# First layer norm split into separate statistics, rstd and normalise stages, with per-chunk dependency tokens for the projections and a re-ordered start-up schedule

A Trainium2 kernel in raw Bass for eight cores, reviewed for correctness before it was run.

## The reference

~~~python
import numpy as np
import jax
import jax.numpy as jnp
def _softmax(x, axis=-1):
    return jax.nn.softmax(x, axis=axis)
def _gelu(x):
    return jax.nn.gelu(x, approximate=True)
def _silu(x):
    return jax.nn.silu(x)
def _sigmoid(x):
    return jax.nn.sigmoid(x)
def _layernorm(x, axis=-1, eps=1e-5):
    m = jnp.mean(x, axis=axis, keepdims=True)
    v = jnp.var(x, axis=axis, keepdims=True)
    return (x - m) / jnp.sqrt(v + eps)
def _scatter_add(tgt, idx, src, axis=0):
    return tgt.at[idx].add(src)
def _segment_sum(src, seg, n):
    return jax.ops.segment_sum(src, seg, n)
kernel_name = 'mk_seq_postln_d1_jaxref_2048_bb01e1'
def setup_inputs(seed: int = 0):
    np.random.seed(seed)
    _w = jnp.asarray
    def _L0_attn_setup():
        import jax, jax.numpy as jnp
        import numpy as np
        D_MODEL = 2048
        N_HEADS = 16
        HEAD_DIM = D_MODEL // N_HEADS
        WINDOW = 256
        G = 16
        LN_EPS = 1e-05
        def _sparse_mask(T, dtype=jnp.float32):
            i = jnp.arange(T)[:, None]
            j = jnp.arange(T)[None, :]
            band = (j <= i) & (j >= i - WINDOW + 1)
            neg = jnp.array(-jnp.inf, dtype)
            mask = jnp.full((G + T, G + T), neg, dtype)
            mask = mask.at[:G, :].set(0.0)
            mask = mask.at[:, :G].set(0.0)
            mask = mask.at[G:, G:].set(jnp.where(band, jnp.array(0.0, dtype), neg))
            return mask
        key = jax.random.key(seed)
        ks = jax.random.split(key, 6)
        B, T, D = (2, 2048, D_MODEL)
        s = 1.0 / np.sqrt(D)
        return {'x': jax.random.normal(ks[0], (B, T, D), jnp.float32), 'global_tokens': jax.random.normal(ks[1], (1, G, D), jnp.float32) * 0.02, 'ln_scale': jnp.ones((D,), jnp.float32), 'ln_bias': jnp.zeros((D,), jnp.float32), 'Wq': jax.random.normal(ks[2], (D, D), jnp.float32) * s, 'Wk': jax.random.normal(ks[3], (D, D), jnp.float32) * s, 'Wv': jax.random.normal(ks[4], (D, D), jnp.float32) * s, 'Wo': jax.random.normal(ks[5], (D, D), jnp.float32) * s}
    _L0_attn_in = _L0_attn_setup()
    def _L0_ffn_setup():
        import jax, jax.numpy as jnp
        import numpy as np
        DIM = 2048
        HID = 5632
        ZERO_POINT = 128.0
        def _qlinear(x, wq, scale):
            W = (wq.astype(jnp.float32) - ZERO_POINT) * scale[:, None]
            return jnp.einsum('bsd,hd->bsh', x, W)
        key = jax.random.key(seed)
        ks = jax.random.split(key, 7)
        B, S = (4, 2048)
        sg = jax.random.uniform(ks[1], (HID,)) * (0.02 / np.sqrt(DIM)) + 0.0001
        su = jax.random.uniform(ks[3], (HID,)) * (0.02 / np.sqrt(DIM)) + 0.0001
        sd = jax.random.uniform(ks[5], (DIM,)) * (0.02 / np.sqrt(HID)) + 0.0001
        return {'x': jax.random.normal(ks[0], (B, S, DIM), dtype=jnp.float32), 'wq_gate': jax.random.randint(ks[2], (HID, DIM), 0, 256, dtype=jnp.int32), 's_gate': sg, 'wq_up': jax.random.randint(ks[4], (HID, DIM), 0, 256, dtype=jnp.int32), 's_up': su, 'wq_down': jax.random.randint(ks[6], (DIM, HID), 0, 256, dtype=jnp.int32), 's_down': sd}
    _L0_ffn_in = _L0_ffn_setup()
    _d = {
        "L0_attn_x": _L0_attn_in["x"],
        "L0_attn_global_tokens": _L0_attn_in["global_tokens"],
        "L0_attn_ln_scale": _L0_attn_in["ln_scale"],
        "L0_attn_ln_bias": _L0_attn_in["ln_bias"],
        "L0_attn_Wq": _L0_attn_in["Wq"],
        "L0_attn_Wk": _L0_attn_in["Wk"],
        "L0_attn_Wv": _L0_attn_in["Wv"],
        "L0_attn_Wo": _L0_attn_in["Wo"],
        "L0_ffn_wq_gate": _L0_ffn_in["wq_gate"],
        "L0_ffn_s_gate": _L0_ffn_in["s_gate"],
        "L0_ffn_wq_up": _L0_ffn_in["wq_up"],
        "L0_ffn_s_up": _L0_ffn_in["s_up"],
        "L0_ffn_wq_down": _L0_ffn_in["wq_down"],
        "L0_ffn_s_down": _L0_ffn_in["s_down"],
    }
    _x0 = _d["L0_attn_x"]
    _d["L0_attn_x"] = jax.random.normal(jax.random.fold_in(jax.random.key(seed), 1), (8, 2048, 2048), dtype=_x0.dtype)
    del _x0
    return _d
def reference(L0_attn_x, L0_attn_global_tokens, L0_attn_ln_scale, L0_attn_ln_bias, L0_attn_Wq, L0_attn_Wk, L0_attn_Wv, L0_attn_Wo, L0_ffn_wq_gate, L0_ffn_s_gate, L0_ffn_wq_up, L0_ffn_s_up, L0_ffn_wq_down, L0_ffn_s_down):
    def _L0_attn_ref(x, global_tokens, ln_scale, ln_bias, Wq, Wk, Wv, Wo):
        import jax, jax.numpy as jnp
        import numpy as np
        D_MODEL = 2048
        N_HEADS = 16
        HEAD_DIM = D_MODEL // N_HEADS
        WINDOW = 256
        G = 16
        LN_EPS = 1e-05
        def _sparse_mask(T, dtype=jnp.float32):
            i = jnp.arange(T)[:, None]
            j = jnp.arange(T)[None, :]
            band = (j <= i) & (j >= i - WINDOW + 1)
            neg = jnp.array(-jnp.inf, dtype)
            mask = jnp.full((G + T, G + T), neg, dtype)
            mask = mask.at[:G, :].set(0.0)
            mask = mask.at[:, :G].set(0.0)
            mask = mask.at[G:, G:].set(jnp.where(band, jnp.array(0.0, dtype), neg))
            return mask
        B, T, D = x.shape
        residual = x
        mu = jnp.mean(x, axis=-1, keepdims=True)
        var = jnp.mean(jnp.square(x - mu), axis=-1, keepdims=True)
        xn = (x - mu) * jax.lax.rsqrt(var + LN_EPS) * ln_scale + ln_bias
        g = jnp.broadcast_to(global_tokens, (B, G, D))
        xg = jnp.concatenate([g, xn], axis=1)
        def proj(W):
            return (xg @ W.T).reshape(B, G + T, N_HEADS, HEAD_DIM)
        Q, K, V = (proj(Wq), proj(Wk), proj(Wv))
        scale = HEAD_DIM ** (-0.5)
        scores = jnp.einsum('bqhd,bkhd->bhqk', Q, K) * scale
        scores = scores + _sparse_mask(T, scores.dtype)[None, None]
        attn = jax.nn.softmax(scores, axis=-1)
        out = jnp.einsum('bhqk,bkhd->bqhd', attn, V).reshape(B, G + T, D)
        out = out[:, G:] @ Wo.T
        return out + residual
    def _L0_ffn_ref(x, wq_gate, s_gate, wq_up, s_up, wq_down, s_down):
        import jax, jax.numpy as jnp
        import numpy as np
        DIM = 2048
        HID = 5632
        ZERO_POINT = 128.0
        def _qlinear(x, wq, scale):
            W = (wq.astype(jnp.float32) - ZERO_POINT) * scale[:, None]
            return jnp.einsum('bsd,hd->bsh', x, W)
        gate = _qlinear(x, wq_gate, s_gate)
        gate = jax.nn.silu(gate)
        up = _qlinear(x, wq_up, s_up)
        return _qlinear(gate * up, wq_down, s_down)
    x = L0_attn_x
    x = _layernorm(x + _L0_attn_ref(x, L0_attn_global_tokens, L0_attn_ln_scale, L0_attn_ln_bias, L0_attn_Wq, L0_attn_Wk, L0_attn_Wv, L0_attn_Wo), axis=-1)
    x = _layernorm(x + _L0_ffn_ref(x, L0_ffn_wq_gate, L0_ffn_s_gate, L0_ffn_wq_up, L0_ffn_s_up, L0_ffn_wq_down, L0_ffn_s_down), axis=-1)
    return x
~~~

## The kernel before

This version passed the check below.

Parts that the change does not touch are left out, as marked.

~~~python
import numpy as np
import ml_dtypes
import concourse.bass as bass
import concourse.mybir as mybir
from concourse.bass_utils import run_bass_kernel_spmd
F32 = mybir.dt.float32
BF16 = mybir.dt.bfloat16
I32 = mybir.dt.int32
I16 = mybir.dt.int16
AX = mybir.AxisListType
AF = mybir.ActivationFunctionType
ALU = mybir.AluOpType
bfdt = ml_dtypes.bfloat16
D = 2048
T = 2048
NH = 16
HD = 128
G = 16
HID = 5632
NHB = HID // 128
NCK = NHB // 4
WIN = 256
NT = T // 128
NB = T // 512
ND = D // 128
EPS = 1e-5
QSCALE = float(HD) ** -0.5
NEG = -1.0e30
KB = 1024
SW = 400
class Sem:
    def __init__(self, nc, name):
        self.g = nc.semaphore(name)
# ... lines 34 to 38 left out
class Queues:
    def __init__(self, done):
        self.done = done
        self.q = {w: [] for w in ("pe", "dve", "act", "sp", "pool")}
        self.seen = {}
    def _need(self, who, toks):
        need = []
        for tk in toks:
            if tk is not None and tk[1] > self.seen.get((who, tk[0]), 0):
                self.seen[(who, tk[0])] = tk[1]
                need.append(tk)
        return need
    def op(self, who, fn, *toks, inc=True):
        need = self._need(who, toks)
        sem = self.done[who] if inc else None
        if sem is not None:
            sem.n += 1
        self.q[who].append((need, fn, sem, 1))
        return (sem, sem.n) if sem is not None else None
    def dma(self, who, sem, out, in_, *toks):
        need = self._need(who, toks)
        sem.n += 16
        self.q[who].append((need, lambda e: e.dma_start(out=out, in_=in_), sem, 16))
        return (sem, sem.n)
    def wait(self, who, *toks):
        self.q[who].append((self._need(who, toks), None, None, 0))
    def emit(self, blk):
        for who, put in (("pe", blk.tensor), ("dve", blk.vector), ("act", blk.scalar),
                         ("sp", blk.sync), ("pool", blk.gpsimd)):
            def body(e, items=self.q[who]):
                for need, fn, sem, k in items:
                    for s, n in need:
# ... lines 71 to 76 left out
def build_nc():
    nc = bass.Bass("TRN2", target_bir_lowering=False)
    x_in = nc.dram_tensor("x", [T, D], F32, kind="ExternalInput").ap()
    g_in = nc.dram_tensor("g", [128, ND * G], F32, kind="ExternalInput").ap()
    lnp_in = nc.dram_tensor("lnp", [128, 2 * ND], F32, kind="ExternalInput").ap()
    wq_in = nc.dram_tensor("wq", [NH, 128, D], F32, kind="ExternalInput").ap()
    wk_in = nc.dram_tensor("wk", [NH, 128, D], F32, kind="ExternalInput").ap()
    wv_in = nc.dram_tensor("wv", [NH // 2, 128, ND * 256], F32, kind="ExternalInput").ap()
    wo_in = nc.dram_tensor("wo", [4, 128, ND * 512], F32, kind="ExternalInput").ap()
    wg_in = nc.dram_tensor("wg", [NHB, 128, D], I32, kind="ExternalInput").ap()
    wu_in = nc.dram_tensor("wu", [NHB, 128, D], I32, kind="ExternalInput").ap()
    wd_in = nc.dram_tensor("wd", [4, NCK, 128, 2048], I32, kind="ExternalInput").ap()
    sg_in = nc.dram_tensor("sgv", [128, NHB], F32, kind="ExternalInput").ap()
    su_in = nc.dram_tensor("suv", [128, NHB], F32, kind="ExternalInput").ap()
    sd_in = nc.dram_tensor("sdv", [128, D], F32, kind="ExternalInput").ap()
    id_in = nc.dram_tensor("ident", [128, 128], BF16, kind="ExternalInput").ap()
    mk_in = nc.dram_tensor("mask", [128, 256], F32, kind="ExternalInput").ap()
    ms_in = nc.dram_tensor("msplit", [128, 256], BF16, kind="ExternalInput").ap()
    out_dram = nc.dram_tensor("out", [T, D], F32, kind="ExternalOutput").ap()
    r2_dram = nc.dram_tensor("r2sp", [T, D], F32, kind="Internal").ap()
    ao_dram = nc.dram_tensor("aosp", [NH, 128, T], BF16, kind="Internal").ap()
    v2_dram = nc.dram_tensor("v2sp", [4, 8, 128, 512], F32, kind="Internal").ap()
# ... lines 99 to 118 left out
    Q = Queues({"pe": Sem(nc, "s_pe"), "dve": Sem(nc, "s_dve"), "act": Sem(nc, "s_act"),
# ... lines 120 to 123 left out
    def sba(name, cols, dt):
        return outer.enter_context(nc.sbuf_tensor(name, [128, cols], dt))
# ... lines 126 to 129 left out
    sut = sba("sutt", NHB, F32)
    epsv = sba("epsvt", 1, F32)
    smt = sba("smt", 8 * 32, F32)
    pb = [outer.enter_context(nc.psum_tensor("pb%d" % i, [128, 512], F32)) for i in range(8)]
# ... lines 134 to 144 left out
    kb = [at("kbt%d" % i, T, BF16, GU + (20 - 16 * i) * KB) for i in range(2)]
    vb = [at("vbt%d" % i, NT * 256, BF16, (WD, GU + 8 * KB)[i]) for i in range(2)]
    A0 = HM + 80 * KB
    sm = [at("smx%d" % i, SW, F32, A0 + 1600 * i) for i in range(3)]
    pt = [at("ptt%d" % i, 512, BF16, A0 + 4800 + 1024 * i) for i in range(3)]
    A1 = TP
    pn = [at("pnt%d" % i, 256, BF16, A1 + 512 * i) for i in range(3)]
    pg = [at("pgt%d" % i, 128, BF16, A1 + 1536 + 256 * i) for i in range(2)]
    zg = at("zgt", 256, BF16, A1 + 2048)
    msplit = at("msplitt", 256, BF16, A1 + 2560)
    aostg = [at("aostg%d" % i, 512, BF16, A1 + 3072 + 1024 * i) for i in range(2)]
    vg = [[at("vgt%d" % (4 * i + k), 256, BF16, A1 + 8192 + 512 * (4 * i + k)) for k in range(4)]
          for i in range(2)]
    kg = [at("kgt%d" % i, G, BF16, A1 + 6144 + 64 * i) for i in range(2)]
    rsum = [at("rsumt%d" % i, 4, F32, A1 + 6272 + 32 * i) for i in range(3)]
    mask = at("maskt", 256, F32, A1 + 6400)
    g_fm = at("g_fmt", ND * G, BF16, A1 + 7424)
    xn2 = [at("xn2t%d" % p, ND * 1024, BF16, X2 + 32 * KB * p) for p in range(2)]
    hmid = at("hmidt", NHB * 1024, BF16, HM)
    woT = at("woTt", 4 * ND * 512, BF16, HM)
    aob = [at("aobt%d" % i, NH * 256, BF16, o) for i, o in enumerate(
        (HM + 64 * KB, HM + 72 * KB, X2 + 56 * KB, HM + 80 * KB))]
    gut = [(at("wgt%d" % i, D, BF16, GU + 8 * KB * i),
            at("wut%d" % i, D, BF16, GU + 8 * KB * i + 4 * KB)) for i in range(3)]
    n2t = [at("n2t%d" % i, D, BF16, SD + 4 * KB * i) for i in range(2)]
    wdt = [at("wdt%d" % i, D, BF16, WD + 4 * KB * i) for i in range(4)]
    wdt += [at("wdx%d" % i, D, BF16, GU + 4 * KB * i) for i in range(6)]
    v1t = [at("v1t%d" % i, D, F32, WD + 8 * KB * i) for i in range(2)]
    silt = [at("silt%d" % i, 512, F32, TP + 2 * KB * i) for i in range(2)]
    sd_bc = at("sd_bct", D, F32, SD)
    v2st = [at("v2st%d" % i, 512, F32, X2 + 2 * KB * i) for i in range(8)]
    v2at = [at("v2at%d" % i, D, F32, X2 + 8 * KB * i) for i in range(2)]
    r2at = [at("r2at%d" % i, D, F32, X2 + 16 * KB + 8 * KB * i) for i in range(2)]
    v2bt = [at("v2bt%d" % i, D, F32, X2 + 8 * KB * i) for i in range(8)]
    def stat_slot(i):
        o = i * 32
        return dict(st=smt[:, o:o + 24], ag=smt[:, o + 24:o + 26], mean=smt[:, o + 24:o + 25],
                    var=smt[:, o + 25:o + 26], sq=smt[:, o + 26:o + 27],
                    rstd=smt[:, o + 27:o + 28], blk=lambda k: smt[:, o + 6 * k:o + 6 * k + 6])
    def rstd_of(sl, *toks):
        t1 = op("dve", lambda e: e.bn_aggr(sl["ag"], sl["st"]), *toks)
        t2 = op("act", lambda e: e.activation(sl["sq"], sl["var"], AF.Sqrt,
                                              bias=epsv[:, 0:1]), t1)
        return op("dve", lambda e: e.reciprocal(sl["rstd"], sl["sq"]), t2)
    def rstd_exp_ln(sl, *toks):
        t1 = op("dve", lambda e: e.bn_aggr(sl["ag"], sl["st"]), *toks)
        t2 = op("act", lambda e: e.activation(sl["sq"], sl["var"], AF.Ln, bias=epsv[:, 0:1]), t1,
                t_eps)
        return op("act", lambda e: e.activation(sl["rstd"], sl["sq"], AF.Exp, scale=-0.5), t2)
    t_id = dma("act", s_c[0], ident[:, :], id_in[:, :])
    t_ln = dma("act", s_c[1], lnp[:, :], lnp_in[:, :])
    t_eps = op("dve", lambda e: e.memset(epsv[:, :], EPS))
    op("act", lambda e: e.activation(stat_slot(7)["sq"], epsv[:, 0:1], AF.Ln), t_eps)
    for b in pg + pt + vg[0] + vg[1] + [zg]:
        t_zero = op("dve", lambda e, b=b: e.memset(b[:, :], 0.0))
    t_x1 = {}
    t_n1 = {}
    t_n1free = {}
    t_wqk = {}
    t_wqkfree = {}
    t_wv = {}
    t_wvfree = {}
    def xslot(tt):
        return tt if tt < 6 else (tt - 6) % 4
    def load_x1(tt, *toks):
        t_x1[tt] = dma("sp", s_x[xslot(tt)], xt[xslot(tt)][:, :],
                       x_in[tt * 128:(tt + 1) * 128, :],
                       t_n1[tt - 6 if tt < 10 else tt - 4] if tt >= 6 else None, *toks)
    def wslot(h, q):
        return 2 * (h % 2) + q
    def load_wqk(h, *toks):
        for q, src in ((0, wk_in), (1, wq_in)):
            s = wslot(h, q)
            t_wqk[(h, q)] = dma("pool", s_wqk[s], wqk[s][:, :], src[h],
                                t_wqkfree.get((h - 2, q)), *toks)
    def load_wv(j, *toks):
        t_wv[j] = dma("pool", s_wv, wvt[:, :], wv_in[j], t_wvfree.get(j - 1), *toks)
    for tt in range(4):
        load_x1(tt)
    load_wv(0, t_x1[2])
    t_g = dma("pool", s_g, g_fm[:, :], g_in[:, :])
    load_wqk(0)
    load_x1(4, t_wv[0])
    load_x1(5)
    t_mask = dma("sp", s_c[2], mask[:, :], mk_in[:, :])
    t_msplit = dma("sp", s_c[4], msplit[:, :], ms_in[:, :])
    bfree = {}
    t_rstd1 = {}
    def ln1_stats(tt):
        sl = stat_slot(tt % 4)
        for e4 in range(4):
            t1 = op("dve", lambda e, e4=e4: e.bn_stats(
                sl["blk"](e4), xt[xslot(tt)][:, e4 * 512:(e4 + 1) * 512]), t_x1[tt])
        t_rstd1[tt] = rstd_exp_ln(sl, t1)
    def ln1_norm(tt):
        sl = stat_slot(tt % 4)
        t_n1[tt] = op("dve", lambda e: e.tensor_scalar(
            n1[tt % 8][:, :], xt[xslot(tt)][:, :], sl["mean"], sl["rstd"], ALU.subtract, ALU.mult),
            t_rstd1[tt], t_n1free.get(tt - 8))
        for nx in (tt + 6, tt + 4):
            if nx < NT and (nx < 10) == (nx == tt + 6):
                load_x1(nx)
    t_xn = {}
    trb = {k: pb[k][:, :].bitcast(BF16) for k in (2, 3, 4, 5, 6, 7)}
    def transposed(tiles, banks, mid=None):
        n = len(tiles)
        per = 4 // n
        w = n * 128
        for g in range(ND // per):
            k, who = banks[g % len(banks)]
            def f(e, g=g, k=k):
                for m in range(per):
                    for i, tt in enumerate(tiles):
                        c = g * per + m
                        o = (m * n + i) * 128
                        ins = e.transpose(trb[k][:, o:o + 128],
                                          n1[tt % 8][:, c * 128:(c + 1) * 128], ident[:, :])
                return ins
            t1 = op("pe", f, t_id, *[t_n1[tt] for tt in tiles], bfree.get(k))
            for tt in tiles:
                t_n1free[tt] = t1
            for m in range(per):
                c = g * per + m
                dst = xnfm[:, c * T + tiles[0] * 128:c * T + tiles[0] * 128 + w]
                src = trb[k][:, m * w:(m + 1) * w]
                if who == "act":
                    t2 = op("act", lambda e, c=c, dst=dst, src=src: e.activation(
                        dst, src, AF.Identity, scale=lnw[:, c:c + 1], bias=lnb[:, c:c + 1]),
                        t1, t_ln)
                else:
                    t2 = op("dve", lambda e, c=c, dst=dst, src=src: e.tensor_scalar(
                        dst, src, lnw[:, c:c + 1], lnb[:, c:c + 1], ALU.mult, ALU.add), t1, t_ln)
                if mid is not None and c == mid[0]:
                    mid[1]()
            bfree[k] = t2
            for tt in tiles:
                t_xn.setdefault(tt, {})[who] = t2
            yield 4
    t_kq = {}
    t_kg = {}
    t_v = {}
    t_vg = {}
    t_s = {}
    t_pv = {}
    npj = [0]
    def pj_bank():
        npj[0] += 1
        return (0, 1)[npj[0] % 2]
    def proj_kq(h, q, b, pair=None):
        w = wqk[wslot(h, q)]
        bank = pj_bank()
        dst = (kb, qb)[q][h % 2]
        c0, n = (b * 512, 512) if pair is None else (b * 512 + pair * 256, 256)
        toks = [t for i in range(c0 // 128, (c0 + n) // 128) for t in t_xn[i].values()]
        for dc in range(ND):
            t1 = op("pe", lambda e, dc=dc: e.matmul(
                pb[bank][:, 0:n], w[:, dc * 128:(dc + 1) * 128],
                xnfm[:, dc * T + c0:dc * T + c0 + n],
                start=(dc == 0), stop=(dc == ND - 1)),
                t_wqk[(h, q)], *toks, bfree.get(bank), inc=(dc == ND - 1))
            if dc < ND - 1:
                yield n // 256
        t_wqkfree[(h, q)] = t1
        bfree[bank] = t_kq[(h, q, b)] = op("act", lambda e: e.activation(
            dst[:, c0:c0 + n], pb[bank][:, 0:n], AF.Copy,
            scale=QSCALE if q else 1.0), t1, t_s.get((h - 2, NT - 1)))
        yield n // 256
    def spare_bank():
        n = nstep[0] - 2
        return pj_bank() if n < 16 else 7 - 2 * (n // 4 % 2)
    def proj_kg(h):
        w = wqk[wslot(h, 0)]
        bank = spare_bank()
        def f(e):
            for dc in range(ND):
                ins = e.matmul(pb[bank][:, 0:G], w[:, dc * 128:(dc + 1) * 128],
                               g_fm[:, dc * G:(dc + 1) * G], start=(dc == 0), stop=(dc == ND - 1))
            return ins
        t1 = op("pe", f, t_wqk[(h, 0)], t_g, bfree.get(bank))
        bfree[bank] = t_kg[h] = op("act", lambda e: e.copy(kg[h % 2][:, :], pb[bank][:, 0:G]),
                                   t1, t_s.get((h - 2, NT - 1)))
        yield 2
    def proj_v(j, tt, who):
        bank = pj_bank()
        dst = vb[j % 2]
        for dc in range(ND):
            t1 = op("pe", lambda e, dc=dc: e.matmul(
                pb[bank][:, 0:256], xnfm[:, dc * T + tt * 128:dc * T + (tt + 1) * 128],
                wvt[:, dc * 256:(dc + 1) * 256], start=(dc == 0), stop=(dc == ND - 1)),
                t_wv[j], *t_xn[tt].values(), bfree.get(bank), inc=(dc == ND - 1))
            if dc < ND - 1:
                yield 1
        t_wvfree[j] = t1
        out = dst[:, tt * 256:(tt + 1) * 256]
        if who == "act":
            t2 = op("act", lambda e: e.copy(out, pb[bank][:, 0:256]), t1, t_n1[4] if j == 1 else None,
                    t_pv.get((2 * j - 3, NT - 1)))
        else:
            t2 = op("dve", lambda e: e.tensor_copy(out, pb[bank][:, 0:256]), t1,
                    t_n1[4] if j == 1 else None,
                    t_pv.get((2 * j - 3, NT - 1)))
        bfree[bank] = t_v[(j, tt)] = t2
        yield 1
    t_vgz = {}
    def proj_vg(j):
        bank = spare_bank()
        def f(e):
            for i in range(2):
                for dc in range(ND):
                    ins = e.matmul(pb[bank][:, i * G:(i + 1) * G],
                                   wvt[:, dc * 256 + i * 128:dc * 256 + (i + 1) * 128],
                                   g_fm[:, dc * G:(dc + 1) * G], start=(dc == 0), stop=(dc == ND - 1))
            return ins
        t1 = op("pe", f, t_wv[j], t_g, bfree.get(bank))
        t_wvfree[j] = t1
        z = zg[:, :].rearrange("p (i u k) -> p i u k", i=2, u=4)
        for u in range(4):
            t2 = op("act", lambda e, u=u: e.copy(
                z[:, :, u, 0:G], pb[bank][:, 0:2 * G].rearrange("p (i k) -> p i k", i=2)),
                t1, t_zero, t_vg.get(j - 1))
        bfree[bank] = t_vgz[j] = t2
        yield 4
    def turn_vg(j):
        n = nstep[0] - 2
        bank = 7 if n < 16 else 7 - 2 * (n // 4 % 2)
        dst = pb[bank][:, :].bitcast(BF16)
        def f(e):
            for i in range(2):
# ... lines 373 to 376 left out
        for u in range(4):
            t2 = op("act", lambda e, u=u: e.copy(
                vg[j % 2][u][32 * u:32 * u + G, :], dst[32 * u:32 * u + G, 0:256]),
                t1, t_zero, t_pv.get((2 * j - 3, NT - 1)))
        bfree[bank] = t_vg[j] = t2
        yield 1
    t_exp = {}
    t_p = {}
# ... lines 385 to 390 left out
    def u_scores(u):
# ... lines 392 to 403 left out
        if t >= 2:
            t2 = op("dve", lambda e: e.copy_predicated(
                own, mask[:, 0:128].bitcast(I32), pb[bank][:, 0:128]), t1, t_mask)
        else:
            t2 = op("dve", lambda e: e.tensor_tensor(own, own, mask[:, 128:256], ALU.add),
                    t1, t_mask)
        t3 = op("dve", lambda e: e.tensor_reduce(r[:, 0:1], pb[bank][:, lo:SW], AX.X, ALU.max,
                                                 negate=True), t2, t_exp.get(u - 3))
        bfree[bank] = t_exp[u] = op("act", lambda e: e.activation(
            s[:, lo:SW], pb[bank][:, lo:SW], AF.Exp, bias=r[:, 0:1], scale=1.0,
            accum_out=r[:, 1:2]), t3, t_p.get(u - 3))
    def u_norm(u):
# ... lines 416 to 425 left out
    def u_trans(u):
# ... lines 427 to 443 left out
        if t > 0:
            t1 = op("act", lambda e: e.copy(p[:, 256:end + 128], trb[k][:, 128:end]), t1, free)
        bfree[k] = t_pt[u] = t1
    def u_pv(u):
# ... lines 448 to 494 left out
        draw(stream, weight / 3)
    nstep = [0]
    def chain(*gens):
        for g in gens:
            for w in g:
                yield w
    def weave(main, side, every):
        have = 0
        for w in main:
            have += w
            yield w
            if have >= every:
                have -= every
                x = next(side, None)
                if x is not None:
                    yield x
        for x in side:
            yield x
    def kq(h, b):
        return chain(proj_kq(h, 0, b), proj_kq(h, 1, b))
    def vt(j, tiles, who):
        return chain(*[proj_v(j, tt, who) for tt in tiles])
    BIG = 1 << 30
    AA = ((6, "act"), (7, "act"))
    AD = ((6, "act"), (7, "dve"))
    def run(*gens):
        draw(chain(*gens), BIG)
    def ln1_next():
        tt = lnq[0]
        lnq[0] += 1
        if tt + 1 < NT:
            ln1_stats(tt + 1)
        ln1_norm(tt)
    def S(tt):
        if tt < NT:
            ln1_stats(tt)
        return
        yield
    def N(tt):
        if tt < NT:
            ln1_norm(tt)
        return
        yield
    def SN(*tiles):
        return chain(*[g for tt in tiles for g in (S(tt + 1), N(tt))])
    def tr(*tiles, banks=AA):
        return transposed(list(tiles), banks)
    def V(*tiles):
        return vt(0, tiles, "act")
    def P(h, q, b):
        return proj_kq(h, q, b)
    def tr0(tt):
        b = [2 + (4 * tt + i) % 6 for i in range(4)]
        return transposed([tt], list(zip(b, ("act", "act", "dve", "act"))),
                          (5, lambda: ln1_stats(tt + 1)) if tt < 3 else None)
    run(S(0), N(0))
    run(tr0(0), N(1))
    run(tr0(1), N(2))
    run(tr0(2), N(3), V(0, 1))
    run(tr0(3), V(2), proj_vg(0), S(4), V(3), N(4))
    load_wqk(1, t_x1[5])
    run(P(0, 0, 0), S(5), proj_kg(0), turn_vg(0), N(5), P(0, 1, 0), S(6))
    st = chain(tr(4, 5), N(6), S(7), V(4, 5), N(7), S(8))
    for t in range(4):
        step((0, t), st, 16)
    run(st)
    run(weave(chain(N(8), S(9), proj_kg(1), P(1, 0, 0), N(9), S(10), P(1, 1, 0)), tr(6, 7), 8))
    run(weave(chain(N(10), S(11), P(0, 0, 1), N(11), S(12), P(0, 1, 1), N(12), S(13), V(6, 7), P(1, 0, 1), N(13), S(14),
                    P(1, 1, 1)), chain(tr(8, 9), tr(10, 11)), 10))
    run(weave(chain(N(14), S(15), V(8, 9), P(0, 0, 2), N(15), P(0, 1, 2), V(10, 11), P(1, 0, 2), P(1, 1, 2)),
              chain(tr(12, 13), tr(14, 15)), 12))
    st = chain(V(12, 13), P(0, 0, 3), V(14, 15), P(0, 1, 3), kq(1, 3))
    draw(st, 12)
    for t in range(4, 16):
        step((0, t), st, 15)
    draw(st, BIG)
    t_xt_done = t_n1[NT - 1]
    t_n1_done = t_n1free[NT - 1]
    t_wo = [None] * 4
    def load_wo(i):
        sl, ch = i // 4, i % 4
        c0 = ch * ND * 128
        t_wo[sl] = dma("pool", s_wos[sl],
                       woT[:, sl * ND * 512 + c0:sl * ND * 512 + c0 + ND * 128],
                       wo_in[sl][:, c0:c0 + ND * 128], t_xt_done, t_n1_done)
    load_wqk(2)
    load_wv(1)
    load_wqk(3)
    AOB = (0, 1, 2, 3, 0, 1, 3, 0)
    t_aob = {}
    t_aofree = {}
    t_x = {}
    t_r2 = {}
    def load_aob(b):
        t_aob[b] = dma("sp", s_aob[AOB[b]],
                       aob[AOB[b]][:, :].rearrange("p (h k) -> p h k", h=NH),
                       ao_dram[:, :, b * 256:(b + 1) * 256].rearrange("h p k -> p h k"),
                       *[t_aofree[i] for i in range(b) if AOB[i] == AOB[b]], t_ao[4 * (NH - 1) + b // 2],
                       (t_proj_done if b else t_wqkfree[(NH - 2, 1)]),
                       *(t_attn if AOB[b] == 3 else ()))
    def load_x(tt):
        t_x[tt] = dma("sp", s_xr[tt % 2], v1t[tt % 2][:, :],
                      x_in[tt * 128:(tt + 1) * 128, :], t_r2.get(tt - 2),
                      t_wvfree[NH // 2 - 1], t_pv[(NH - 3, NT - 1)])
    order = iter([(h, t) for h in range(NH) for t in range(NT)][16:])
    for h in range(2, NH):
        j = h // 2
        for b in range(NB):
# ... lines 603 to 607 left out
            elif j + 1 < NH // 2:
                v = [vt(j + 1, range(2 * b, 2 * b + 2), "dve")]
            head = [proj_kg(h)] if b == 0 else []
            if b == 0:
                gens = head + [kq(h, b)] + v
            else:
                gens = head + v + [kq(h, b)]
            if h == 2 and b == 0:
                gens = gens[:-1] + [proj_vg(1)] + gens[-1:] + [turn_vg(1)]
            if h % 2 == 1 and j + 1 < NH // 2 and b == NB - 1:
                gens = [proj_vg(j + 1)] + gens[:-1] + [turn_vg(j + 1)] + gens[-1:]
            weight = 64 + (64 if h == 2 else 32 if v else 0)
            st = chain(*gens)
            i = (h - 2) * NB + b
            n = 5 if i % 4 == 1 and i < 48 else 4
            draw(st, 12)
            for _ in range(n):
                step(next(order), st, (weight - 12) / n)
            if h == NH - 1 and b == 2:
                load_aob(0)
                load_x(0)
                load_x(1)
            draw(st, BIG)
            if i % 3 == 2 and i // 3 < 16:
                load_wo(i // 3)
        if h % 2 == 0 and j + 1 < NH // 2:
            load_wv(j + 1)
        if h + 2 < NH:
            load_wqk(h + 2)
    t_proj_done = (Q.done["pe"], Q.done["pe"].n)
    t_sd = [None]
# ... lines 639 to 643 left out
    nsil = [0]
    def load_gu(p, hb, *toks):
        s = hb % 3
        dma("pool", s_gu[s], gut[s][0][:, :], wg_in[hb], t_attn[0], *toks)
        t_gul[(p, hb)] = dma("pool", s_gu[s], gut[s][1][:, :], wu_in[hb])
    def center(tile, *toks):
        return op("dve", lambda e: e.tensor_scalar(tile[:, :], tile[:, :], -128.0, None,
                                                   ALU.add), *toks)
    def center_gu(p, hb):
        center(gut[hb % 3][0], t_gul[(p, hb)])
# ... lines 654 to 658 left out
    def transpose_quarter(tt, b):
# ... lines 660 to 669 left out
        dst = xn2[p][:, :].rearrange("p (c k) -> p c k", c=ND)
        bfree[bank] = t_xn2[tt] = op("act", lambda e: e.copy(
            dst[:, 4 * b:4 * b + 4, tl * 128:(tl + 1) * 128],
            trv[bank - 6][:, 0:512].rearrange("p (c k) -> p c k", c=4)), t1)
    def wo_tile(tt):
        b, half = tt // 2, tt % 2
        sl = stat_slot(tt % 2)
        v1 = v1t[tt % 2]
        for e4 in range(4):
            bank = e4 % (2 if tt == 0 else 4)
            for hc in range(NH):
                t1 = op("pe", lambda e, e4=e4, bank=bank, hc=hc: e.matmul(
                    pb[bank][:, :],
                    aob[AOB[b]][:, hc * 256 + half * 128:hc * 256 + half * 128 + 128],
                    woT[:, (e4 * ND + hc) * 512:(e4 * ND + hc + 1) * 512],
                    start=(hc == 0), stop=(hc == NH - 1)),
                    t_aob[b], t_wo[e4], bfree.get(bank), inc=(hc == NH - 1))
                yield 2
            part = v1[:, e4 * 512:(e4 + 1) * 512]
            t2 = op("dve", lambda e, part=part, bank=bank: e.scalar_tensor_tensor(
                part, part, 2.0, pb[bank][:, :], ALU.mult, ALU.add), t1, t_x[tt])
            bfree[bank] = t2
            t3 = op("dve", lambda e, part=part, e4=e4: e.bn_stats(sl["blk"](e4), part), t2)
            if e4 in (1, 2) and tt > 0:
                transpose_quarter(tt - 1, 2 * e4 - 2)
                transpose_quarter(tt - 1, 2 * e4 - 1)
        if half == 1:
            t_aofree[b] = t1
# ... lines 698 to 701 left out
        t_n2[tt] = op("dve", lambda e: e.tensor_scalar(
            n2[:, :], v1[:, :], sl["mean"], sl["rstd"], ALU.subtract, ALU.mult),
            t4, t_n2free.get(tt - 2), *t_attn, *t_ao_done)
        t5 = op("dve", lambda e: e.tensor_scalar(
            v1[:, :], v1[:, :], sl["mean"], sl["rstd"], ALU.subtract, ALU.mult), t_n2[tt])
        t_r2[tt] = dma("sp", s_r2s[tt % 2], r2_dram[tt * 128:(tt + 1) * 128, :], v1[:, :], t5)
        if tt + 2 < NT:
            load_x(tt + 2)
    load_aob(1)
    load_aob(2)
    st = wo_tile(0)
    for u in order:
        step(u, st, 18)
    for _ in range(3):
        step(None, st, 18)
    t_attn = [(Q.done[w], Q.done[w].n) for w in ("pe", "dve", "act")]
    t_ao_done = [t_ao[4 * NH - 2], t_ao[4 * NH - 1]]
    load_aob(3)
    draw(st, BIG)
    for tt in range(1, NT):
        draw(wo_tile(tt), BIG)
        if tt in (4, 7, 10):
# ... lines 724 to 730 left out
    def gate_up_block(p, hb):
        w = gut[hb % 3]
        for tc in range(2):
            banks = []
            for gu in range(2):
                bank = ngrp[0] % 6
                ngrp[0] += 1
                def f(e, gu=gu, bank=bank, tc=tc):
                    for dc in range(ND):
                        ins = e.matmul(pb[bank][:, :], w[gu][:, dc * 128:(dc + 1) * 128],
                                       xn2[p][:, dc * 1024 + tc * 512:dc * 1024 + tc * 512 + 512],
                                       start=(dc == 0), stop=(dc == ND - 1))
                    return ins
                t1 = op("pe", f, t_guw[(p, hb)], t_xn2[8 * p + 3], t_xn2[8 * p + 7],
                        bfree.get(bank))
                banks.append((bank, t1))
            s = nsil[0] % 2
            nsil[0] += 1
            (bg, tg), (bu, tu) = banks
            bfree[bg] = op("act", lambda e, bg=bg, s=s: e.activation(
                silt[s][:, :], pb[bg][:, :], AF.Silu, scale=sgt[:, hb:hb + 1]),
                tg, sil_free.get(s), t_sgu)
            hsl = hmid[:, hb * 1024 + tc * 512:hb * 1024 + (tc + 1) * 512]
# ... lines 754 to 769 left out
    def nwd(p):
        return 4 if p == 0 else 10
    def load_wd(p, k, *toks):
        b = k % nwd(p)
        t_wdl[(p, k)] = dma("pool", s_wd[b], wdt[b][:, :], wd_in[k // NCK, k % NCK], *toks)
    def center_wd(p, k):
        t_wdw[(p, k)] = center(wdt[k % nwd(p)], t_wdl[(p, k)])
    def down_mm(p, k, ti, first, last, *toks):
        def f(e):
            for j in range(4):
# ... lines 780 to 784 left out
            return ins
        return op("pe", f, t_wdw[(p, k)], *toks)
    def after_chunk(p, k, t1, tail_hook):
        t_dn[(p, k)] = t1
# ... lines 789 to 796 left out
    def down_a(hook):
        for k in range(4 * NCK):
            e4, ck = k // NCK, k % NCK
            for ti in range(8):
                t1 = down_mm(0, k, ti, ck == 0, ck == NCK - 1, t_h[(0, 4 * ck + 3)],
                             bfree.get(ti) if ck == 0 else None)
                if ck == NCK - 1:
                    s = nv[0] % 8
                    nv[0] += 1
                    bfree[ti] = op("dve", lambda e, s=s, ti=ti, e4=e4: e.tensor_tensor(
                        v2st[s][:, :], pb[ti][:, :], sd_bc[:, e4 * 512:(e4 + 1) * 512], ALU.mult),
                        t1, t_sd[0], t_gu[(0, NHB - 1)], s_v2s[s].tok)
                    t_v2s[(e4, ti)] = dma("sp", s_v2s[s], v2_dram[e4, ti], v2st[s][:, :],
                                          bfree[ti])
            after_chunk(0, k, t1, hook)
# ... lines 812 to 823 left out
    def ln3_tile(ti):
        s = ti % 2
        sl = stat_slot(s)
        v = v2at[s]
        t1 = op("dve", lambda e: e.tensor_tensor(v[:, :], v[:, :], r2at[s][:, :], ALU.add),
                *t_lnld[ti])
        for e4 in range(4):
            t2 = op("dve", lambda e, e4=e4: e.bn_stats(sl["blk"](e4), v[:, e4 * 512:(e4 + 1) * 512]),
                    t1)
        t3 = rstd_of(sl, t2)
        t4 = op("dve", lambda e: e.tensor_scalar(v[:, :], v[:, :], sl["mean"], sl["rstd"],
                                                 ALU.subtract, ALU.mult), t3)
        t_lnst[ti] = dma("sp", s_out[s], out_dram[ti * 128:(ti + 1) * 128, :], v[:, :], t4)
    def down_b():
# ... lines 838 to 843 left out
        t_add = {}
        def evac(e4, ti, t1):
            s = ti % 2
            vs = v2bt[ti][:, e4 * 512:(e4 + 1) * 512]
            bfree[ti] = op("dve", lambda e: e.tensor_tensor(
                silt[s][:, :], pb[ti][:, :], sd_bc[:, e4 * 512:(e4 + 1) * 512], ALU.mult),
                t1, sil_free.get(s))
            who = "pool" if e4 < 3 else "dve"
            t_add[ti] = sil_free[s] = op(who, lambda e: e.tensor_tensor(vs, vs, silt[s][:, :], ALU.add),
                                         bfree[ti], t_res[ti])
        def stats(e4, ti):
            sl = stat_slot(ti)
            t_st[ti] = op("dve", lambda e: e.bn_stats(
                sl["blk"](e4), v2bt[ti][:, e4 * 512:(e4 + 1) * 512]), t_add[ti])
        def finish_tile(ti):
            sl = stat_slot(ti)
            v = v2bt[ti]
            t3 = rstd_of(sl, t_st[ti])
            n = 4 if ti == 7 else 1
            w = D // n
            if n > 1:
                t5 = op("dve", lambda e: e.scalar_tensor_tensor(
                    sl["sq"], sl["mean"], -1.0, sl["rstd"], ALU.mult, ALU.mult), t3)
            for q in range(n):
                part = v[:, q * w:(q + 1) * w]
                if q % 2 == 0:
                    t4 = op("dve", lambda e, part=part: e.tensor_scalar(
                        part, part, sl["mean"], sl["rstd"], ALU.subtract, ALU.mult), t3)
                else:
                    t4 = op("act", lambda e, part=part: e.activation(
                        part, part, AF.Identity, scale=sl["rstd"], bias=sl["sq"]), t5)
                dma(("sp", "act")[q % 2], s_out[(ti + q) % 2],
                    out_dram[(8 + ti) * 128:(9 + ti) * 128, q * w:(q + 1) * w], part, t4)
        none = lambda k: None
        for k in range(3 * NCK + 1):
            e4, ck = k // NCK, k % NCK
            for ti in range(8):
                t1 = down_mm(1, k, ti, ck == 0, ck == NCK - 1, t_h[(1, 4 * ck + 3)],
                             bfree.get(ti) if ck == 0 else None)
                if ck == NCK - 1:
                    evac(e4, ti, t1)
            after_chunk(1, k, t1, none)
            if ck == 1 and e4 > 0:
                for ti in range(8):
                    stats(e4 - 1, ti)
        late = list(range(3 * NCK + 3, 4 * NCK))
        for ti in range(8):
# ... lines 891 to 898 left out
    def hook_a(hb):
        if hb == 1:
            for b in range(4):
                transpose_quarter(NT - 1, b)
            t_sd[0] = dma("sp", s_sd, sd_bc[:, :], sd_in[:, :], t_n2free[NT - 1], t_n2free[NT - 2])
        if NHB - 8 <= hb < NHB - 4:
            load_wd(0, hb - NHB + 8, t_r2[NT - 1], t_r2[NT - 2])
        if hb == NHB - 1:
            center_wd(0, 0)
# ... lines 908 to 981 left out
_NC_CACHE = {}
# ... lines 983 to 991 left out
~~~

## The change

The change shortens the start of the kernel. The first layer norm is cut into three pieces (bn_stats and bn_aggr on the Vector engine, Ln and Exp on the Scalar engine, the normalise on the Vector engine), so that the statistics of the next tile can be queued early and the engines overlap better. The Q, K and V projections now wait per contraction chunk through `t_xn[tile][dc]` instead of for a whole tile's transposes, so the first matmuls can start sooner. The weave order, the evacuation engines of tiles 4 and 5 and the time of `load_wqk(1)` are adjusted to match.

~~~diff
--- before.py
+++ after.py
@@ -185,13 +185,8 @@
         t1 = op("dve", lambda e: e.bn_aggr(sl["ag"], sl["st"]), *toks)
         t2 = op("act", lambda e: e.activation(sl["sq"], sl["var"], AF.Sqrt,
                                               bias=epsv[:, 0:1]), t1)
         return op("dve", lambda e: e.reciprocal(sl["rstd"], sl["sq"]), t2)
-    def rstd_exp_ln(sl, *toks):
-        t1 = op("dve", lambda e: e.bn_aggr(sl["ag"], sl["st"]), *toks)
-        t2 = op("act", lambda e: e.activation(sl["sq"], sl["var"], AF.Ln, bias=epsv[:, 0:1]), t1,
-                t_eps)
-        return op("act", lambda e: e.activation(sl["rstd"], sl["sq"], AF.Exp, scale=-0.5), t2)
     t_id = dma("act", s_c[0], ident[:, :], id_in[:, :])
     t_ln = dma("act", s_c[1], lnp[:, :], lnp_in[:, :])
     t_eps = op("dve", lambda e: e.memset(epsv[:, :], EPS))
     op("act", lambda e: e.activation(stat_slot(7)["sq"], epsv[:, 0:1], AF.Ln), t_eps)
@@ -228,15 +223,21 @@
     load_x1(5)
     t_mask = dma("sp", s_c[2], mask[:, :], mk_in[:, :])
     t_msplit = dma("sp", s_c[4], msplit[:, :], ms_in[:, :])
     bfree = {}
+    t_ag1 = {}
     t_rstd1 = {}
     def ln1_stats(tt):
         sl = stat_slot(tt % 4)
         for e4 in range(4):
-            t1 = op("dve", lambda e, e4=e4: e.bn_stats(
+            op("dve", lambda e, e4=e4: e.bn_stats(
                 sl["blk"](e4), xt[xslot(tt)][:, e4 * 512:(e4 + 1) * 512]), t_x1[tt])
-        t_rstd1[tt] = rstd_exp_ln(sl, t1)
+        t_ag1[tt] = op("dve", lambda e: e.bn_aggr(sl["ag"], sl["st"]))
+    def ln1_rstd(tt):
+        sl = stat_slot(tt % 4)
+        op("act", lambda e: e.activation(sl["sq"], sl["var"], AF.Ln, bias=epsv[:, 0:1]),
+           t_ag1[tt], t_eps)
+        t_rstd1[tt] = op("act", lambda e: e.activation(sl["rstd"], sl["sq"], AF.Exp, scale=-0.5))
     def ln1_norm(tt):
         sl = stat_slot(tt % 4)
         t_n1[tt] = op("dve", lambda e: e.tensor_scalar(
             n1[tt % 8][:, :], xt[xslot(tt)][:, :], sl["mean"], sl["rstd"], ALU.subtract, ALU.mult),
@@ -273,13 +274,13 @@
                         t1, t_ln)
                 else:
                     t2 = op("dve", lambda e, c=c, dst=dst, src=src: e.tensor_scalar(
                         dst, src, lnw[:, c:c + 1], lnb[:, c:c + 1], ALU.mult, ALU.add), t1, t_ln)
+                for tt in tiles:
+                    t_xn.setdefault(tt, {})[c] = t2
                 if mid is not None and c == mid[0]:
                     mid[1]()
             bfree[k] = t2
-            for tt in tiles:
-                t_xn.setdefault(tt, {})[who] = t2
             yield 4
     t_kq = {}
     t_kg = {}
     t_v = {}
@@ -294,15 +295,15 @@
         w = wqk[wslot(h, q)]
         bank = pj_bank()
         dst = (kb, qb)[q][h % 2]
         c0, n = (b * 512, 512) if pair is None else (b * 512 + pair * 256, 256)
-        toks = [t for i in range(c0 // 128, (c0 + n) // 128) for t in t_xn[i].values()]
+        tiles = range(c0 // 128, (c0 + n) // 128)
         for dc in range(ND):
             t1 = op("pe", lambda e, dc=dc: e.matmul(
                 pb[bank][:, 0:n], w[:, dc * 128:(dc + 1) * 128],
                 xnfm[:, dc * T + c0:dc * T + c0 + n],
                 start=(dc == 0), stop=(dc == ND - 1)),
-                t_wqk[(h, q)], *toks, bfree.get(bank), inc=(dc == ND - 1))
+                t_wqk[(h, q)], *[t_xn[i][dc] for i in tiles], bfree.get(bank), inc=(dc == ND - 1))
             if dc < ND - 1:
                 yield n // 256
         t_wqkfree[(h, q)] = t1
         bfree[bank] = t_kq[(h, q, b)] = op("act", lambda e: e.activation(
@@ -330,9 +331,9 @@
         for dc in range(ND):
             t1 = op("pe", lambda e, dc=dc: e.matmul(
                 pb[bank][:, 0:256], xnfm[:, dc * T + tt * 128:dc * T + (tt + 1) * 128],
                 wvt[:, dc * 256:(dc + 1) * 256], start=(dc == 0), stop=(dc == ND - 1)),
-                t_wv[j], *t_xn[tt].values(), bfree.get(bank), inc=(dc == ND - 1))
+                t_wv[j], t_xn[tt][dc], bfree.get(bank), inc=(dc == ND - 1))
             if dc < ND - 1:
                 yield 1
         t_wvfree[j] = t1
         out = dst[:, tt * 256:(tt + 1) * 256]
@@ -529,15 +530,18 @@
         if tt < NT:
             ln1_stats(tt)
         return
         yield
-    def N(tt):
-        if tt < NT:
-            ln1_norm(tt)
+    def A(tt):
+        ln1_rstd(tt)
         return
         yield
-    def SN(*tiles):
-        return chain(*[g for tt in tiles for g in (S(tt + 1), N(tt))])
+    def N(tt):
+        ln1_norm(tt)
+        return
+        yield
+    def ANS(tt):
+        return chain(A(tt), N(tt), S(tt + 1))
     def tr(*tiles, banks=AA):
         return transposed(list(tiles), banks)
     def V(*tiles):
         return vt(0, tiles, "act")
@@ -545,24 +549,24 @@
         return proj_kq(h, q, b)
     def tr0(tt):
         b = [2 + (4 * tt + i) % 6 for i in range(4)]
         return transposed([tt], list(zip(b, ("act", "act", "dve", "act"))),
-                          (5, lambda: ln1_stats(tt + 1)) if tt < 3 else None)
-    run(S(0), N(0))
-    run(tr0(0), N(1))
-    run(tr0(1), N(2))
+                          (5, lambda: ln1_rstd(tt + 1)) if tt < 3 else None)
+    run(S(0), A(0), N(0), S(1))
+    run(tr0(0), N(1), S(2))
+    run(tr0(1), N(2), S(3))
     run(tr0(2), N(3), V(0, 1))
-    run(tr0(3), V(2), proj_vg(0), S(4), V(3), N(4))
-    load_wqk(1, t_x1[5])
-    run(P(0, 0, 0), S(5), proj_kg(0), turn_vg(0), N(5), P(0, 1, 0), S(6))
-    st = chain(tr(4, 5), N(6), S(7), V(4, 5), N(7), S(8))
+    run(tr0(3), V(2), proj_vg(0), S(4), V(3), ANS(4))
+    run(P(0, 0, 0), proj_kg(0), turn_vg(0), A(5), N(5), P(0, 1, 0), S(6))
+    st = chain(tr(4, 5, banks=AD), A(6), V(4), N(6), S(7), V(5), ANS(7))
     for t in range(4):
         step((0, t), st, 16)
     run(st)
-    run(weave(chain(N(8), S(9), proj_kg(1), P(1, 0, 0), N(9), S(10), P(1, 1, 0)), tr(6, 7), 8))
-    run(weave(chain(N(10), S(11), P(0, 0, 1), N(11), S(12), P(0, 1, 1), N(12), S(13), V(6, 7), P(1, 0, 1), N(13), S(14),
+    load_wqk(1, t_x1[7])
+    run(weave(chain(proj_kg(1), P(1, 0, 0), ANS(8), P(1, 1, 0), ANS(9)), tr(6, 7), 8))
+    run(weave(chain(P(0, 0, 1), ANS(10), P(0, 1, 1), ANS(11), V(6, 7), ANS(12), P(1, 0, 1), ANS(13),
                     P(1, 1, 1)), chain(tr(8, 9), tr(10, 11)), 10))
-    run(weave(chain(N(14), S(15), V(8, 9), P(0, 0, 2), N(15), P(0, 1, 2), V(10, 11), P(1, 0, 2), P(1, 1, 2)),
+    run(weave(chain(V(8, 9), ANS(14), P(0, 0, 2), ANS(15), P(0, 1, 2), V(10, 11), P(1, 0, 2), P(1, 1, 2)),
               chain(tr(12, 13), tr(14, 15)), 12))
     st = chain(V(12, 13), P(0, 0, 3), V(14, 15), P(0, 1, 3), kq(1, 3))
     draw(st, 12)
     for t in range(4, 16):
~~~

## The check

The check is the build for the chip, then a run in the instruction-level simulator with its race detector on. The run must end, and the outputs must be finite and agree with the reference within bounds. The ways it can end:

A. it passes
B. a data race: two accesses to the same memory (SBUF, PSUM or DRAM) that nothing orders, a PSUM bank conflict among them
C. a semaphore race: a wait that different increments can meet, or an increment or clear that is not ordered with a wait and can change what the wait sees
D. deadlock or hang: instructions wait on each other for ever, whether the build finds the cycle, the simulator stops, or the run times out
E. NaN or inf turns up in an output or on the way
F. wrong values: finite, but they differ from the reference by more than the check allows
G. a read of memory that was never written or still holds another tile's data, or an access out of bounds
H. the build refuses the kernel: no space, an operand or instruction that the hardware rules do not allow, or a check of the builder such as low-precision accumulation
I. the chip stops the program with an error

## The review, before the run

**Ordering model.** This is raw Bass. `Queues._need` emits a wait only for a token that is passed. It applies no same-engine exemption: a DVE token given to a DVE op becomes a real wait on `s_dve`. These visible same-engine hazards in the old code pass such a token:
- `copy_predicated` to `tensor_reduce` through `t2`.
- The in-place `v1` rewrite in `wo_tile` through `t_n2[tt]`, which is only a WAR.
- bn_stats to bn_aggr through `*toks`.
- Ln to Exp through `t2`.

**Least trusted place: the rewritten statistics chain.**
- `ln1_stats` issues four bn_stats that write `sl["blk"](0..3)`, columns 0 to 23 of the slot. It then issues `op("dve", lambda e: e.bn_aggr(sl["ag"], sl["st"]))` with no token. `sl["st"]` is exactly those 24 columns. The old code passed the last bn_stats token here.
- The five ops are adjacent in the DVE queue, so no other wait falls between them. The bn_stats waits are on `t_x1[tt]`, which says nothing about bn_stats completion.
- `ln1_rstd` has the same shape on ACT. Ln writes `sl["sq"]`, and the next ACT op is Exp reading `sl["sq"]`, issued with no token. The old one passed `t2`.
- The Trainium skill's VectorE page says the drain between consecutive DVE ops does not make a same-engine read-after-write safe. It reports stale reads measured for a small statistic consumed by the next op, and the same for a ScalarE result used as the next op's scale operand.
- Both pairs run for all 16 tiles. The first is tile 0 at `run(S(0), A(0), N(0), S(1))`, slot 0. A detector that orders accesses by semaphore completion would stop there.

**Slot reuse (`tt % 4`).** N(tt-4) waits on Exp(tt-4), and Ln(tt-4) waited on `t_ag1[tt-4]`. The `blk` WAR against the old bn_aggr is therefore closed. The `rstd` WAR is closed because Ln(tt) waits on `t_ag1[tt]`, a DVE count later than norm(tt-4).

**Per-chunk tokens.** `t_xn[i][c] = t2` is recorded per chunk c. `proj_kq` waits `t_xn[i][dc]` for each of its tiles, and `proj_v` waits `t_xn[tt][dc]`. Each matmul reads only chunk dc, so this is sufficient.

**Trace order and missing keys.**
- `mid` calls `ln1_rstd(tt + 1)` after S(tt+1) in all three cases.
- In the second weave, tr(10,11) is the ninth side item, at weight 90. N(11) is traced at 64.
- In the third weave, tr(14,15) begins at 108, and N(15) is traced at 64.
- N(12) needs `t_n1free[4]` and N(14) needs `t_n1free[6]`. Both are set in earlier runs.
- `t_x1[7]` exists from N(1), and `t_x1[10]` from N(6), before S(10).
- ANS(15) calls S(16), which the `tt < NT` test skips.

**Loads and x slots.** `load_x1` still waits for the norm of the slot's previous tile, which follows its bn_stats on DVE. The x loads on one DMA semaphore remain ordered through consumers.

**PSUM.** Banks 6 and 7 with `AD` are still guarded by `bfree[k]`, taken from the last evacuation of the group. A group uses one engine. `proj_kq` and `proj_v` use `pj_bank` with `bfree`.

**Deadlock.** Every token refers to an op already traced and the queues follow trace order, so no cycle can form. Moving `load_wqk(1)` behind `t_x1[7]` delays it only.

**Numerics.** The formulas are unchanged: Ln(var + eps), then Exp at -0.5. In-order functional execution would give the same values, so the hazard would show as a reported race rather than wrong numbers.

Remaining doubt: the detector may count program order on one engine as ordering.

A 25%, B 65%, C 2%, D 1%, E 1%, F 3%, G 2%, H 1%, I 0%

Forecast: B

## The result

The version failed with a data race.

~~~text
RaceCondition: Single-core race (core 0)
READ(smt) without proper synchronization with prior op WRITE(smt) which is DVE instruction #16, but this READ is only synchronized with DVE instructions through #0.
Prior Instruction I-18214 : DVE BNStats out=[dt.float32@smt_set:[[256, 128], [1, 6]]] in=[dt.float32@xt0_44_set:[[2048, 128], [1, 512]]]  update:S[s_dve]++1
Current Instruction I-18218 : DVE BNStatsAggregate out=[dt.float32@smt_set+24:[[256, 128], [1, 2]]] in=[dt.float32@smt_set:[[256, 128], [1, 24]]]  update:S[s_dve]++1
~~~

## The repair

A later version passed the same check. Against the failing version:

~~~diff
--- before.py
+++ after.py
@@ -223,26 +223,29 @@
     load_x1(5)
     t_mask = dma("sp", s_c[2], mask[:, :], mk_in[:, :])
     t_msplit = dma("sp", s_c[4], msplit[:, :], ms_in[:, :])
     bfree = {}
     t_ag1 = {}
     t_rstd1 = {}
     def ln1_stats(tt):
         sl = stat_slot(tt % 4)
         for e4 in range(4):
-            op("dve", lambda e, e4=e4: e.bn_stats(
+            t1 = op("dve", lambda e, e4=e4: e.bn_stats(
                 sl["blk"](e4), xt[xslot(tt)][:, e4 * 512:(e4 + 1) * 512]), t_x1[tt])
-        t_ag1[tt] = op("dve", lambda e: e.bn_aggr(sl["ag"], sl["st"]))
+            if e4 == 3:
+                t_ag1[tt] = op("dve", lambda e: e.bn_aggr(sl["ag"], sl["st"]), t1)
+            yield 0
     def ln1_rstd(tt):
         sl = stat_slot(tt % 4)
-        op("act", lambda e: e.activation(sl["sq"], sl["var"], AF.Ln, bias=epsv[:, 0:1]),
-           t_ag1[tt], t_eps)
-        t_rstd1[tt] = op("act", lambda e: e.activation(sl["rstd"], sl["sq"], AF.Exp, scale=-0.5))
+        t1 = op("act", lambda e: e.activation(sl["sq"], sl["var"], AF.Ln, bias=epsv[:, 0:1]),
+                t_ag1[tt], t_eps)
+        t_rstd1[tt] = op("act", lambda e: e.activation(sl["rstd"], sl["sq"], AF.Exp, scale=-0.5),
+                         t1)
     def ln1_norm(tt):
         sl = stat_slot(tt % 4)
         t_n1[tt] = op("dve", lambda e: e.tensor_scalar(
             n1[tt % 8][:, :], xt[xslot(tt)][:, :], sl["mean"], sl["rstd"], ALU.subtract, ALU.mult),
             t_rstd1[tt], t_n1free.get(tt - 8))
         for nx in (tt + 6, tt + 4):
             if nx < NT and (nx < 10) == (nx == tt + 6):
                 load_x1(nx)
     t_xn = {}
@@ -493,86 +496,95 @@
         draw(stream, weight / 3)
         if 0 <= n - 3 < len(units):
             u_pv(n - 3)
         draw(stream, weight / 3)
     nstep = [0]
     def chain(*gens):
         for g in gens:
             for w in g:
                 yield w
-    def weave(main, side, every):
+    def pace(main, side, every):
         have = 0
         for w in main:
             have += w
             yield w
             if have >= every:
                 have -= every
                 x = next(side, None)
                 if x is not None:
                     yield x
-        for x in side:
-            yield x
+    def weave(main, side, every):
+        return chain(pace(main, side, every), side)
     def kq(h, b):
         return chain(proj_kq(h, 0, b), proj_kq(h, 1, b))
     def vt(j, tiles, who):
         return chain(*[proj_v(j, tt, who) for tt in tiles])
     BIG = 1 << 30
     AA = ((6, "act"), (7, "act"))
     AD = ((6, "act"), (7, "dve"))
     def run(*gens):
         draw(chain(*gens), BIG)
     def ln1_next():
         tt = lnq[0]
         lnq[0] += 1
         if tt + 1 < NT:
             ln1_stats(tt + 1)
         ln1_norm(tt)
     def S(tt):
-        if tt < NT:
-            ln1_stats(tt)
-        return
-        yield
+        return ln1_stats(tt) if tt < NT else iter(())
     def A(tt):
         ln1_rstd(tt)
         return
         yield
     def N(tt):
         ln1_norm(tt)
         return
         yield
     def ANS(tt):
         return chain(A(tt), N(tt), S(tt + 1))
+    def rolling(first):
+        for tt in range(first, NT):
+            for k, w in enumerate(S(tt)):
+                if k < 2:
+                    run((A, N)[k](tt - 1))
+                yield w
+        run(A(NT - 1), N(NT - 1))
+    SIX = list(zip((2, 3, 4, 5, 6, 7, 2, 3), ("act", "act", "dve", "act", "act", "dve", "act", "act")))
     def tr(*tiles, banks=AA):
         return transposed(list(tiles), banks)
-    def V(*tiles):
-        return vt(0, tiles, "act")
+    def V(*tiles, by="act"):
+        return vt(0, tiles, by)
     def P(h, q, b):
         return proj_kq(h, q, b)
     def tr0(tt):
         b = [2 + (4 * tt + i) % 6 for i in range(4)]
         return transposed([tt], list(zip(b, ("act", "act", "dve", "act"))),
                           (5, lambda: ln1_rstd(tt + 1)) if tt < 3 else None)
     run(S(0), A(0), N(0), S(1))
     run(tr0(0), N(1), S(2))
     run(tr0(1), N(2), S(3))
     run(tr0(2), N(3), V(0, 1))
-    run(tr0(3), V(2), proj_vg(0), S(4), V(3), ANS(4))
-    run(P(0, 0, 0), proj_kg(0), turn_vg(0), A(5), N(5), P(0, 1, 0), S(6))
-    st = chain(tr(4, 5, banks=AD), A(6), V(4), N(6), S(7), V(5), ANS(7))
+    run(tr0(3), V(2, by="dve"), proj_vg(0), S(4), V(3), ANS(4))
+    load_wqk(1, t_x1[6])
+    run(P(0, 0, 0), proj_kg(0), turn_vg(0), A(5), N(5), P(0, 1, 0))
+    run(weave(tr(4, 5, banks=SIX), S(6), 8))
+    run(A(6), N(6), pace(V(4, 5), S(7), 6), A(7), N(7))
+    ln = chain(S(8), rolling(9))
+    run(pace(chain(proj_kg(1), P(1, 0, 0)), ln, 6))
+    run(weave(pace(P(1, 1, 0), ln, 8), tr(6, 7, banks=SIX), 4))
+    run(pace(P(0, 0, 1), ln, 8))
+    run(weave(pace(chain(P(0, 1, 1), V(6, 7), P(1, 0, 1), P(1, 1, 1)), ln, 8),
+              chain(tr(8, 9, banks=SIX), tr(10, 11, banks=SIX)), 8))
+    st = weave(pace(chain(V(8, 9), P(0, 0, 2), P(0, 1, 2), V(10, 11), P(1, 0, 2), P(1, 1, 2)), ln, 8),
+               chain(tr(12, 13), tr(14, 15)), 12)
     for t in range(4):
-        step((0, t), st, 16)
-    run(st)
-    load_wqk(1, t_x1[7])
-    run(weave(chain(proj_kg(1), P(1, 0, 0), ANS(8), P(1, 1, 0), ANS(9)), tr(6, 7), 8))
-    run(weave(chain(P(0, 0, 1), ANS(10), P(0, 1, 1), ANS(11), V(6, 7), ANS(12), P(1, 0, 1), ANS(13),
-                    P(1, 1, 1)), chain(tr(8, 9), tr(10, 11)), 10))
-    run(weave(chain(V(8, 9), ANS(14), P(0, 0, 2), ANS(15), P(0, 1, 2), V(10, 11), P(1, 0, 2), P(1, 1, 2)),
-              chain(tr(12, 13), tr(14, 15)), 12))
+        step((0, t), st, 50)
+    run(st, ln)
     st = chain(V(12, 13), P(0, 0, 3), V(14, 15), P(0, 1, 3), kq(1, 3))
     draw(st, 12)
     for t in range(4, 16):
         step((0, t), st, 15)
     draw(st, BIG)
     t_xt_done = t_n1[NT - 1]
     t_n1_done = t_n1free[NT - 1]
     t_wo = [None] * 4
     def load_wo(i):
~~~

## Which parts matter

Each of these was run through the same check:

- only the part of the repair at lines 544 to 547 (from `def tr(*tiles, banks=AA):`) of the failing version: failed with a data race, as before
- the repair without its part at lines 558 to 569 (from `run(tr0(3), V(2), proj_vg(0), S(4), V(3), ANS(4))`) of the failing version: passed the check

## Why

**The fault.** `ln1_stats` issues four bn_stats that write `sl["blk"](0)` to `sl["blk"](3)`, which are columns 0 to 23 of a statistics slot. It then issues `op("dve", lambda e: e.bn_aggr(sl["ag"], sl["st"]))`, which reads exactly those 24 columns. That call passes no token. In this `Queues` class a wait exists only for a token that is passed, so bn_aggr starts without any wait on `s_dve`. The old `rstd_exp_ln(sl, t1)` passed the last bn_stats token to bn_aggr through `*toks`, and the split lost it.

**How the message arises.** The visible DVE ops before the first statistics are one memset of `epsv` and the memsets over `pg + pt + vg[0] + vg[1] + [zg]`. Those are 2 + 3 + 4 + 4 + 1 = 14, so 15 in all. The bn_stats with `e4 == 0` for tile 0 is therefore DVE instruction 16, which matches "DVE instruction #16". The operands agree: the output is `smt` at offset 0 (slot 0, block 0) and the input is `xt0`. Only tile 0 has both slot 0 and x slot 0, since tiles 6, 10 and 14 use x slot 0 with statistics slot 2. The reader is four instructions later, I-18214 to I-18218, with input `[1, 24]`: it is tile 0's bn_aggr.

No DVE op up to that point has waited on `s_dve`. The memsets take no tokens and the bn_stats wait only on `t_x1[tt]`, a DMA semaphore. Hence "only synchronized with DVE instructions through #0".

**A second place of the same shape.** In `ln1_rstd`, Ln writes `sl["sq"]` and Exp reads it next on the same engine with no token. The run stopped before any report on it, so no run shows whether the checker would object there. By the code it is the same omission.

**What repairs it.** Two things in the first part of the repair:
- `t1 = op("dve", ...)` for bn_stats, and `t1` passed to bn_aggr when `e4 == 3`. For tile 0 that is a wait for `s_dve` to reach 19, which covers the writes of instructions 16 to 19.
- `t1 = op("act", ...)` for Ln, and `t1` passed to Exp.

These restore the two orderings of the version before. They add real semaphore waits, so they cure the race and do not merely silence the check.

**What has nothing to do with it.** The new schedule from `run(tr0(3), V(2, by="dve"), ...)` through `run(st, ln)` is not needed: the repair without that part passed. The part at lines 544 to 547, which holds the `by` argument of `V`, left the race as before when run alone. `pace`, `SIX` and `rolling` do not touch the bn_aggr or Exp waits. The `yield 0` and the new `S` belong together, because `ln1_stats` has become a generator that must be drawn; they serve interleaving and add no wait. The per-chunk `t_xn[i][dc]` tokens of the change stay in the repaired version, which passed.

**Not settled.** No run applies only the two tokens to the failing version. The smallest repair would keep `ln1_stats` a plain function, pass the last bn_stats token to bn_aggr, and pass Ln's token to Exp (not run). Nor does any run separate the DVE token from the ACT token.

## On a chip

Harm is likely on a chip: the Trainium skill's page "VectorE: DVE Perf Modes" reports measured stale reads on trn2 between consecutive DVE ops without a semaphore, and says that a single intervening DVE op removed them. By that measure block 3, written directly before bn_aggr, is the exposed one, while the block 0 write that the tool named has three ops in between. The bn_stats to bn_aggr pair itself, and the Ln to Exp pair, are not among the cases measured there.

## The review in hindsight

The review was right in both letter and place. The deciding step was to read `_need` as emitting a wait only for tokens that are passed, and then to compare the new bn_aggr call with the old one, which received the last bn_stats token. It also named tile 0, slot 0 as the first occurrence, which the message confirms.

Its remaining doubt, that the detector "may count program order on one engine as ordering", is answered by the message: both instructions are DVE instructions and the read was still refused. The review listed old same-engine pairs that all passed tokens, which was already evidence against that doubt. It could also have counted the 15 memsets ahead of the first bn_stats to state the semaphore values; it left the numbers out. The Ln to Exp pair that it named beside this one was repaired too, but no run shows it failing.

## What to carry to other kernels

When a helper in a hand-synchronised kernel is split or inlined, compare every call's token list before and after, including tokens between ops on the same engine. In this checker, adjacency in the DVE queue did not order a read after a write. The read needs an explicit drain before it or a wait that covers the producer's completion, either on the producer's semaphore or through another engine's op that waited on it, as `ln1_norm` gets for `sl["mean"]` through `t_rstd1[tt]`. The skill reports stale same-engine reads on the chip as well, so such a token should not be dropped as redundant.
